# A change to a kernel

A Trainium2 kernel in raw Bass. Each change is traced through the code before it is run; then its result is given, and at the end why.

## The inputs

From the reference program:

~~~python
kernel_name = 'mk_conv_preact_d4_conv_nhwc64_99d737'
~~~

The reference program's inputs, by name, type and shape:

~~~text
x: float32 [4, 128, 64, 64]
L0_conv_W_in: float32 [256, 64]
L0_conv_conv_w: float32 [128, 4]
L0_conv_conv_b: float32 [128]
L0_conv_W_x: float32 [36, 128]
L0_conv_W_dt: float32 [128, 4]
L0_conv_b_dt: float32 [128]
L0_conv_A_log: float32 [128, 16]
L0_conv_Dp: float32 [128]
L0_conv_W_out: float32 [64, 128]
L1_conv_W_in: float32 [256, 64]
L1_conv_conv_w: float32 [128, 4]
L1_conv_conv_b: float32 [128]
L1_conv_W_x: float32 [36, 128]
L1_conv_W_dt: float32 [128, 4]
L1_conv_b_dt: float32 [128]
L1_conv_A_log: float32 [128, 16]
L1_conv_Dp: float32 [128]
L1_conv_W_out: float32 [64, 128]
L2_conv_conv_w: float32 [16, 128]
L2_conv_W1: float32 [3456, 3456]
L2_conv_b1: float32 [3456]
L2_conv_W2: float32 [3456, 3328]
L2_conv_b2: float32 [3328]
L2_conv_out_w: float32 [128, 13]
~~~

## The kernel

This version passes the check below. Parts that the changes do not touch are left out, as marked.

~~~python
import concourse.bass as bass
from concourse import mybir
from contextlib import ExitStack
fp32 = mybir.dt.float32
fp32r = mybir.dt.float32r
fp16 = mybir.dt.float16
bf16 = mybir.dt.bfloat16
ALU = mybir.AluOpType
ACT = mybir.ActivationFunctionType
AX = mybir.AxisListType
EXP_LN_TABLES = "natural_log_exp_and_others"
P = 128
B, T, N, F = 4, 128, 64, 64
PIX = N * F
G = F // 2
D = 128
S = 16
R = 4
TAPS = 4
BANK = 512
def wait(eng, sem, value):
    if isinstance(value, int) and value <= 0:
        return
    eng.wait_ge(sem, value)
class Memory:
    def __init__(self, nc, tag):
        self.nc, self.tag, self.stack = nc, tag, ExitStack()
    def __enter__(self):
        self.stack.__enter__()
        return self
    def __exit__(self, *e):
        return self.stack.__exit__(*e)
    def sb(self, name, shape, dt=fp32):
        return self.stack.enter_context(self.nc.sbuf_tensor(f"{self.tag}_{name}", shape, dt))
    def ps(self, name, shape, dt=fp32):
        return self.stack.enter_context(self.nc.psum_tensor(f"{self.tag}_{name}", shape, dt))
class Semaphores:
    def __init__(self, nc):
        self.nc, self.stack, self.taken = nc, ExitStack(), []
    def __call__(self, name):
        self.taken.append(self.stack.enter_context(self.nc.semaphore(name)))
# ... lines 42 to 48 left out
            def _(sp):
                for s in self.taken:
                    sp.sem_clear(s)
# ... lines 52 to 108 left out
            def _(pe):
                pe.wait_ge(s_chain, 1)
                nc.tensor.matmul(mean_ps[:, 0:B * G], C["mean_of_pairs"][:, :], pair_sum[:, :],
                                 start=True, stop=True).then_inc(s_mean, 1)
                pe.wait_ge(s_chain, 6)
                nc.tensor.matmul(var_ps[:, 0:B * G], C["mean_of_sums"][:, :], spread[:, :],
                                 start=True, stop=True).then_inc(s_var, 1)
            @block.scalar
            def _(act):
                act.wait_ge(s_chain, 7)
                nc.scalar.activation(root[:, :], var[:, :], ACT.Sqrt).then_inc(s_root, 1)
def mamba_weights(nc, sem, tag, W, C, M):
    with Memory(nc, tag + "w") as m:
# ... lines 122 to 142 left out
        with nc.Block() as block:
            @block.sync
            def _(sp):
                col = lambda a: a.rearrange("(p o) -> p o", o=1)
                sp.dma_start(w_in[:, :, :], W["W_in"].rearrange("(h p) f -> p h f", p=P)).then_inc(s_load, 16)
                sp.dma_start(cw[:, :], W["conv_w"]).then_inc(s_load, 16)
                sp.dma_start(wx[:, :], W["W_x"]).then_inc(s_load, 16)
                sp.dma_start(wdt[:, :], W["W_dt"]).then_inc(s_load, 16)
                sp.dma_start(wout[:, :], W["W_out"]).then_inc(s_load, 16)
                sp.dma_start(dp[:, :], col(W["Dp"])).then_inc(s_load, 16)
                sp.dma_start(M["conv_b"][:, :], col(W["conv_b"])).then_inc(s_load, 16)
                sp.dma_start(M["b_dt"][:, :], col(W["b_dt"])).then_inc(s_load, 16)
                sp.dma_start(M["A"][:, :], W["A_log"]).then_inc(s_load, 16)
            @block.scalar
            def _(act):
                act.wait_ge(s_load, 9 * 16)
                nc.scalar.activation(M["A"][:, :], M["A"][:, :], ACT.Exp).then_inc(s_exp, 1)
            @block.vector
            def _(dve):
                dve.wait_ge(s_load, 9 * 16)
                for k in range(TAPS):
                    back = TAPS - 1 - k
# ... lines 165 to 198 left out
def mamba_norm(nc, sem, tag, scale_g, bias_g, C, scale_c, bias_c):
    with Memory(nc, tag + "n") as m:
        rows = m.sb("rows", [1, 2, B, 2, F])
# ... lines 202 to 206 left out
            def _(dve):
                for k, src in enumerate((scale_g, bias_g)):
                    for copy in range(2):
                        for e in range(2):
                            nc.vector.tensor_copy(
                                rows[0:1, k, :, copy, :].rearrange("p b (g e) -> p b g e", e=2)[:, :, :, e],
                                src[0:1, :].rearrange("p (b g) -> p b g", b=B)).then_inc(s_rows, 1)
                dve.wait_ge(s_cols, 2 * B)
                for k, dst in enumerate((scale_c, bias_c)):
                    nc.vector.tensor_copy(dst[:, :].rearrange("p (b c) -> p b c", b=B),
                                          cols[:, k * B:(k + 1) * B].unsqueeze(2).to_broadcast([P, B, CHUNKS // B]))
            @block.tensor
            def _(pe):
                pe.wait_ge(s_rows, 8)
                for k in range(2):
                    for b in range(B):
                        nc.tensor.matmul(cols[:, k * B + b:k * B + b + 1],
                                         rows[0:1, k, b, :, :].rearrange("p c f -> p (c f)"),
                                         C["one"][0:1, 0:1], start=True, stop=True).then_inc(s_cols, 1)
CHUNK_N = 8
CHUNKS = B * N // CHUNK_N
COLS = CHUNK_N * F
# ... lines 229 to 236 left out
def mamba_layer(nc, sem, tag, X, C, M, scale_c, bias_c):
    c_dram = nc.dram_tensor(f"{tag}_c_rows", (2, S, TOK), fp32, kind="Internal").ap()
    with Memory(nc, tag) as m:
# ... lines 240 to 261 left out
        s_edge = sem(f"{tag}_edges_cleared")
# ... lines 263 to 294 left out
        s_x = sem(f"{tag}_x_updated")
        def half(h):
            return slice(h * HALF, (h + 1) * HALF)
        def load_xs(sp, n):
            wait(sp, s_turn, n)
            src = X[:, bass.ds(n * COLS, COLS)].rearrange("p (n f) -> p n f", f=F)
# ... lines 301 to 311 left out
        def pe_prep(pe, n, par, k):
# ... lines 313 to 320 left out
            if k in (1, 2):
# ... lines 322 to 324 left out
                src = xt[:, half(h)].rearrange("p (j t) -> p j t", t=T)
                dst = prep_ps[:, half(h)].rearrange("p (j t) -> p j t", t=T)
                for pair in range(2):
                    back = 2 * pair
# ... lines 329 to 426 left out
        def act_unit(act, c, par, s):
# ... lines 428 to 434 left out
            nc.scalar.activation(seq(decay[:, s % DECAYS, :]), seq(dt[:, par, :]), ACT.Exp,
                                 scale=M["A"][:, s:s + 1]).then_inc(s_decay, 1)
# ... lines 437 to 480 left out
        def pool_prep(pool, n, par, k):
# ... lines 482 to 490 left out
            if k == 13:
# ... lines 492 to 494 left out
                nc.gpsimd.tensor_tensor(dtu[:, par, :], dt[:, par, :], u[:, :], ALU.mult).then_inc(s_dtu, 1)
        def pool_product(pool, c, par, s):
# ... lines 497 to 499 left out
            nc.gpsimd.tensor_tensor(state[:, s % STATES, :], state[:, s % STATES, :], c_row[:, s % C_ROWS, :],
                                    ALU.mult).then_inc(s_hc, 1)
# ... lines 502 to 552 left out
        with nc.Block() as block:
            @block.sync
            def _(sp):
                sp.wait_ge(s_edge, 1)
                load_xs(sp, 0)
                load_xs(sp, 1)
                write_c(sp, 0, 0)
                for c in range(CHUNKS):
                    for k in range(S):
                        sp_unit(sp, c, c % 2, k, c < LAST)
                sp.wait_ge(s_xs, 32 * CHUNKS)
                sp.wait_ge(s_cw, 16 * CHUNKS)
                for i in range(C_ROWS):
                    sp.wait_ge(s_crow[i], 16 * CHUNKS * S // C_ROWS)
            @block.tensor
            def _(pe):
                for k in range(S):
                    pe_prep(pe, 0, 0, k)
                run(pe, pe_unit)
                for s in range(S - LAG, S):
                    pe_sum(pe, LAST, LAST % 2, s)
                pe_out(pe, LAST, False)
            @block.scalar
            def _(act):
                act.preload_act_table_set(EXP_LN_TABLES)
                for k in range(S):
                    act_prep(act, 0, 0, k)
                run(act, act_both)
            @block.vector
            def _(dve):
                for k in range(S):
                    dve_prep(dve, 0, 0, k)
                run(dve, dve_unit)
                dve_gate(dve, LAST, LAST % 2)
                dve_add(dve, LAST)
            @block.gpsimd
            def _(pool):
                nc.gpsimd.memset(xs[0:1, :, 1, :], 0.0).then_inc(s_edge, 1)
                nc.gpsimd.memset(zero[:, :], 0.0).then_inc(s_edge, 1)
                for slot in range(DECAYS):
                    nc.gpsimd.memset(decay[:, slot, :].rearrange("p (q t) -> p q t", t=T)[:, :, 0:1],
                                     0.0).then_inc(s_zero, 1)
                for k in range(S):
                    pool_prep(pool, 0, 0, k)
                run(pool, pool_unit)
                pool_product(pool, LAST, LAST % 2, S - 1)
GRID = 4
SIDE = N // GRID
L = SIDE * SIDE
ROWS = GRID * GRID * B
TOP = L // 10
OC = P // 10 + 1
HID = TOP * P + L
KT = HID // P
# ... lines 607 to 609 left out
ROWS_PER_BANK = 16
PAIRS_OF_PARTS = ((0, 0), (0, 1), (0, 2), (1, 0), (1, 1), (2, 0))
TERMS = len(PAIRS_OF_PARTS)
def top_blocks(nc, sem, tag, X, C, W, scale_g, bias_g):
    rec_dram = nc.dram_tensor(f"{tag}_rec", (3, 2, ROWS, WCOLS), bf16, kind="Internal").ap()
    with Memory(nc, tag) as m:
# ... lines 616 to 632 left out
        with Memory(nc, tag + "a") as a:
            xn = a.sb("xn", [P, B * PIX])
            shared = a.sb("shared", [P, HID])
            small = a.sb("small", [P, 3 * P])
# ... lines 637 to 641 left out
            keep = a.sb("keep", [ROWS, L])
# ... lines 643 to 659 left out
            s_load = sem(f"{tag}_small_loaded")
# ... lines 661 to 668 left out
            s_step = sem(f"{tag}_choice_step")
# ... lines 670 to 674 left out
            with nc.Block() as block:
                @block.sync
                def _(sp):
                    sp.dma_start(conv_w, W["conv_w"]).then_inc(s_load, 16)
                    sp.dma_start(out_w, W["out_w"]).then_inc(s_load, 16)
                    for i in range(WSLOTS):
                        load_tile(sp, i)
                @block.gpsimd
                def _(pool):
                    nc.gpsimd.memset(shift, 0.0).then_inc(s_clear, 1)
                @block.scalar
                def _(act):
                    act.preload_act_table_set(EXP_LN_TABLES)
                    act.wait_ge(s_score, 1)
                    nc.scalar.activation(ex[:, :], score_ps[0:ROWS, 0:L], ACT.Exp,
                                         accum_out=total[:, 0:1]).then_inc(s_exp, 1)
                    for i in range(0, ROWS // 2, 2):
                        act.wait_ge(s_xt, i + 1)
                        wait(act, s_feat, i - 1)
                        nc.scalar.activation(xt[:, i % 2 * 2:i % 2 * 2 + 2, :, :].rearrange("p a b c -> p (a b c)"),
                                             xt_ps[i % 2][:, :], ACT.Copy).then_inc(s_xtc[0], 1)
                @block.vector
                def _(dve):
                    n_step = [0]
                    def step(ins):
                        n_step[0] += 1
                        ins.then_inc(s_step, 1)
                        dve.wait_ge(s_step, n_step[0])
# ... lines 703 to 705 left out
                    nc.vector.tensor_tensor(out_left[:, :], out_w, out_bf[:, 0, :], ALU.subtract).then_inc(s_parts, 1)
# ... lines 707 to 709 left out
                    nc.vector.tensor_tensor(out_bf[:, 2, :], out_left[:, :], out_bf[:, 1, :], ALU.subtract).then_inc(s_parts, 1)
# ... lines 711 to 713 left out
                    for e in range(2):
                        for k, src in enumerate((scale_g, bias_g)):
                            nc.vector.tensor_copy(per_col[:, k, :].rearrange("p (g e) -> p g e", e=2)[:, :, e],
                                                  src[:, :]).then_inc(s_mul, 1)
# ... lines 718 to 726 left out
                    for n in range(B):
                        for i in range(GRID):
                            nc.vector.tensor_tensor(xn_v[:, i, n], x_v[:, i, n], col(0, n), ALU.mult).then_inc(s_mul, 1)
                    for n in range(B):
                        for i in range(GRID):
                            dve.wait_ge(s_mul, 4 + n * GRID + i + 1)
                            nc.vector.tensor_tensor(xn_v[:, i, n], xn_v[:, i, n], col(1, n), ALU.add).then_inc(s_xn, 1)
# ... lines 734 to 736 left out
                    src = prob[:, :]
                    for k in range(4):
                        step(nc.vector.max(best[:, k, :], src))
                        if k < 3:
                            step(nc.vector.match_replace(out=left[:, k % 2, :], in_to_replace=best[:, k, :],
                                                         in_values=src, imm_value=-1.0))
                            src = left[:, k % 2, :]
                    edge = best[:, (TOP - 1) // 8, (TOP - 1) % 8:(TOP - 1) % 8 + 1]
# ... lines 745 to 758 left out
                    nc.vector.tensor_tensor(keep[:, :], keep[:, :], prob[:, :], ALU.add).then_inc(s_pick, 1)
# ... lines 760 to 767 left out
                    for h in range(2):
# ... lines 769 to 771 left out
                        nc.vector.tensor_tensor(
                            picker[:, h, :, :], picker[:, h, :, :],
                            feat[:, KT - 2 + h, :].unsqueeze(2).to_broadcast([P, ROWS, TOP]), ALU.mult).then_inc(s_pick, 1)
# ... lines 775 to 780 left out
                    for q in range(4):
                        rows = slice(q * ROWS_PER_BANK, (q + 1) * ROWS_PER_BANK)
# ... lines 783 to 785 left out
                def _(pe):
# ... lines 787 to 817 left out
                    for i in range(ROWS // 2):
# ... lines 819 to 821 left out
                        for rr in range(2):
                            r = 2 * i + rr
                            q, at = divmod(r, ROWS_PER_BANK)
# ... lines 825 to 829 left out
        with Memory(nc, tag + "b") as b_:
# ... lines 831 to 847 left out
            s_kept = sem(f"{tag}_rec_written")
# ... lines 849 to 858 left out
            with nc.Block() as block:
                @block.sync
                def _(sp):
                    sp.dma_start(b1[:, :], W["b1"].rearrange("(o n) -> o n", o=1)).then_inc(s_bias, 16)
                    sp.dma_start(b2[:, :], W["b2"].rearrange("(o n) -> o n", o=1)).then_inc(s_bias, 16)
                    for i in range(WSLOTS, len(tiles)):
                        load_tile(sp, i)
                    for part, ready in ((0, s_high), (1, s_mid), (2, s_low)):
                        sp.wait_ge(ready, len(pieces(OUT)))
                        for c, width in ((0, WCOLS), (1, OUT - WCOLS)):
                            sp.dma_start(rec_dram[part, c, :, 0:width],
                                         rec[part][c * ROWS:(c + 1) * ROWS, 0:width]).then_inc(s_kept, 16)
                    sp.wait_ge(s_kept, 6 * 16)
                @block.tensor
                def _(pe):
# ... lines 874 to 894 left out
                    for j in range(16):
                        pe.wait_ge(s_relu, ready[j])
                        rows = P if 16 + j < KT else ROWS
# ... lines 898 to 905 left out
                def _(act):
                    act.wait_ge(s_used, 2 * KT)
                    for i, lo, hi, n in pieces(HID):
                        nc.scalar.activation(hidden[0:n, i * BANK + lo:i * BANK + hi], acc[i][0:n, lo:hi],
                                             ACT.Relu).then_inc(s_relu, 1)
                    act.wait_ge(s_used, 4 * KT)
                    for i, lo, hi, n in pieces(OUT):
                        nc.scalar.activation(rec[0][0:n, i * BANK + lo:i * BANK + hi], acc[i][0:n, lo:hi],
                                             ACT.Copy).then_inc(s_high, 1)
                    for x, (i, lo, hi, n) in enumerate(pieces(OUT)):
                        act.wait_ge(s_left, x + 1)
                        at = slice(i * BANK + lo, i * BANK + hi)
                        nc.scalar.activation(rec[1][0:n, at], rec_left[0:n, at], ACT.Copy).then_inc(s_mid, 1)
                @block.vector
                def _(dve):
# ... lines 921 to 928 left out
                    for x, (i, lo, hi, n) in enumerate(pieces(OUT)):
                        dve.wait_ge(s_high, max(y for y, piece in enumerate(pieces(OUT)) if piece[0] == i) + 1)
                        at = slice(i * BANK + lo, i * BANK + hi)
                        nc.vector.tensor_tensor(rec_left[0:n, at], acc[i][0:n, lo:hi], rec[0][0:n, at],
                                                ALU.subtract).then_inc(s_left, 1)
                    for x, (i, lo, hi, n) in enumerate(pieces(OUT)):
                        dve.wait_ge(s_left, x + 1)
                        dve.wait_ge(s_mid, x + 1)
                        at = slice(i * BANK + lo, i * BANK + hi)
                        nc.vector.tensor_tensor(rec[2][0:n, at], rec_left[0:n, at], rec[1][0:n, at],
                                                ALU.subtract).then_inc(s_low, 1)
        with Memory(nc, tag + "c") as c_:
# ... lines 941 to 945 left out
            with nc.Block() as block:
                @block.sync
                def _(sp):
                    for term, (copy, _) in enumerate(PAIRS_OF_PARTS):
                        for c, n in ((0, WCOLS // L), (1, OC - WCOLS // L)):
                            first = term * OC + c * (WCOLS // L)
                            sp.dma_start(grid[first:first + n, :].rearrange("o (r l) -> o r l", l=L),
                                         rec_dram[copy, c, :, 0:n * L].rearrange("r (o l) -> o r l", l=L)).then_inc(s_grid, 16)
                @block.tensor
                def _(pe):
                    pe.wait_ge(s_grid, 2 * TERMS * 16)
                    for i in range(ROWS // 2):
                        wait(pe, s_add, i - 7)
                        nc.tensor.matmul(acc[i % 8][:, :], out_wt[:, :], grid[:, i * BANK:(i + 1) * BANK],
                                         start=True, stop=True).then_inc(s_o, 1)
                @block.vector
                def _(dve):
                    Xv = X[:, :].rearrange("p (n h w) -> p n h w", n=B, h=N)
                    for i in range(ROWS // 2):
                        g, n = divmod(2 * i, B)
                        gi, gj = divmod(g, GRID)
                        dve.wait_ge(s_o, i + 1)
                        at = Xv[:, n:n + 2, gi * SIDE:(gi + 1) * SIDE, gj * SIDE:(gj + 1) * SIDE]
                        nc.vector.tensor_tensor(
                            at, at, acc[i % 8][:, :].rearrange("p (n h w) -> p n h w", n=2, h=SIDE), ALU.add).then_inc(s_add, 1)
# ... lines 971 to 999 stand in the diff
        quad = m.sb("quad", [P, N // 2 * G])
        four = m.sb("four", [P, N // 2 * G // 2])
        s_step = sem(f"{tag}_average_step")
        with nc.Block() as block:
            @block.vector
            def _(dve):
                n_step = [0]
                def step(ins):
                    n_step[0] += 1
                    ins.then_inc(s_step, 1)
                    dve.wait_ge(s_step, n_step[0])
                for b in range(B):
                    xv = X[:, b * PIX:(b + 1) * PIX].rearrange("p (q e) -> p q e", e=2)
                    rows = pair[:, :].rearrange("p (y e g) -> p y e g", e=2, g=G)
# ... lines 1014 to 1016 left out
                    per = lambda t: t[:, b * G:(b + 1) * G].unsqueeze(1).to_broadcast([P, N // 2, G])
                    step(nc.vector.tensor_tensor(pair[:, :], xv[:, :, 0], xv[:, :, 1], ALU.add))
                    step(nc.vector.tensor_tensor(qv, rows[:, :, 0, :], rows[:, :, 1, :], ALU.add))
                    step(nc.vector.scalar_tensor_tensor(qv, qv, 0.25, per(scale_g), ALU.mult, ALU.mult))
                    step(nc.vector.tensor_tensor(ov, qv, per(bias_g), ALU.add))
# ... lines 1022 to 1024 left out
                    step(nc.vector.tensor_tensor(four[:, :], o2[:, :, 0], o2[:, :, 1], ALU.add))
                    step(nc.vector.tensor_tensor(o4, f[:, :, 0, :], f[:, :, 1, :], ALU.add))
                    step(nc.vector.tensor_scalar(o4, o4, 0.25, None, ALU.mult))
def attention(nc, sem, tag, C, n, small, full, small_out):
    W = min(BANK, n)
    NB = n // W
    MT = n // P
    QT = n // P
    PARTS = min(2, NB)
    KEYS = n // PARTS
    PMT = KEYS // P
    EXPW = min(2 * BANK, KEYS)
    EXN = n // EXPW
    SLOTS = min(4, 2 * NB)
    G4 = MT // NB
    V = 2 * P + 16
# ... lines 1041 to 1048 stand in the diff
        s_sb = m.sb("s_sb", [P, 2, n])
        eh = m.sb("eh", [P, PARTS, KEYS], fp16)
        el = m.sb("el", [P, PARTS, KEYS], fp16)
        et = m.sb("et", [P, 2, 2 * PARTS, PMT, P], fp16)
        tile_max = m.sb("tile_max", [P, 2, NB])
        row_max = m.sb("row_max", [P, 1])
        shift = m.sb("shift", [P, 2])
        inv = m.sb("inv", [P, 2])
        low = m.sb("low", [P, 2, P])
        out = m.sb("out", [P, 2, P])
        s_ps = [m.ps(f"s_ps{i}", [P, BANK]) for i in range(SLOTS)]
        o_ps = [m.ps(f"o_ps{i}", [P, BANK]) for i in range(2)]
        t_ps = m.ps("t_ps", [P, BANK])
# ... lines 1062 to 1067 left out
        s_s = sem(f"{tag}_scores")
        s_copy = sem(f"{tag}_scores_copied")
        s_rmax = sem(f"{tag}_row_max")
        s_neg = sem(f"{tag}_shift_ready")
        s_eh = sem(f"{tag}_exp_high")
        s_e = sem(f"{tag}_exp_ready")
        s_el = sem(f"{tag}_exp_low")
        s_et = [sem(f"{tag}_exp_turned{i}") for i in range(2 * PARTS)]
        s_pv = sem(f"{tag}_values_added")
        s_inv = sem(f"{tag}_denominator_inverse")
        s_low = sem(f"{tag}_low_values_scaled")
# ... lines 1079 to 1084 stand in the diff
            count = b * BLOCKS + blk
            if b >= 2:
                wait(dve, s_s, (b - 1) * QT * NB)
                for part in range(PARTS):
                    wait(dve, s_vt[part], 32 * (b - 1))
            if full:
                rows = W // F
                src = X[:, b * PIX + blk * W:b * PIX + (blk + 1) * W].rearrange("p (h g e) -> p h g e", h=rows, e=2)
                x = xn[:, :]
                dst = x.rearrange("p (h g e) -> p h g e", h=rows, e=2)
                per = lambda t: t[:, b * G:(b + 1) * G].unsqueeze(1).unsqueeze(3).to_broadcast([P, rows, G, 2])
                wait(dve, s_xl, count)
                nc.vector.tensor_tensor(dst, src, per(scale_g), ALU.mult).then_inc(s_mul, 1)
                dve.wait_ge(s_mul, count + 1)
                nc.vector.tensor_tensor(dst, dst, per(bias_g), ALU.add).then_inc(s_xn, 1)
                dve.wait_ge(s_xn, count + 1)
            else:
                x = small[:, b, cols]
            nc.vector.tensor_copy(xh[:, b % 2, cols], x).then_inc(s_xh, 1)
            dve.wait_ge(s_xh, count + 1)
            nc.vector.tensor_tensor(xl[:, b % 2, cols], x, xh[:, b % 2, cols], ALU.subtract).then_inc(s_xl, 1)
# ... lines 1106 to 1109 left out
        def pe_scores(pe, b, i, par, kb):
            r = b * QT + i
            step = r * NB + kb
            if kb == 0:
                wait(pe, s_xl, (b + 1) * BLOCKS)
            wait(pe, s_copy, step + 1 - SLOTS)
            mine = bass.ds(i * P, P)
            keys = slice(kb * W, (kb + 1) * W)
# ... lines 1118 to 1121 left out
        def pe_values(pe, b, i, par, kb):
            r = b * QT + i
            for mt in range(kb * G4, (kb + 1) * G4):
                part, j = mt // PMT, mt % PMT
# ... lines 1126 to 1129 left out
                if j == 0:
                    wait(pe, s_vt[part], 32 * (b + 1))
# ... lines 1132 to 1144 left out
        def pe_turn(pe, b, i, par):
            r = b * QT + i
            wait(pe, s_out, r + 1)
            wait(pe, s_x, r)
            nc.tensor.transpose(t_ps[:, 0:P], out[:, par, :], C["ident"][:, :]).then_inc(s_ot, 1)
        def act_exp(act, b, i, par, j):
            r = b * QT + i
            part, off = j * EXPW // KEYS, j * EXPW % KEYS
            if j == 0:
                wait(act, s_neg, r + 1)
            if off == 0 and not is_first(b, i, 0):
                wait(act, s_et[(1 - par) * PARTS + part], turned_before(r, par))
            src = s_sb[:, par, j * EXPW:(j + 1) * EXPW]
            nc.scalar.activation(eh[:, part, off:off + EXPW], src, ACT.Exp, bias=shift[:, par:par + 1]).then_inc(s_eh, 1)
            nc.scalar.activation(src, src, ACT.Exp, bias=shift[:, par:par + 1]).then_inc(s_e, 1)
        def act_low(act, b, i, par):
# ... lines 1161 to 1163 left out
            nc.scalar.activation(low[:, par, :], o_ps[par][:, 0:P], ACT.Copy, scale=inv[:, par:par + 1]).then_inc(s_low, 1)
        def pool_low(pool, b, i, par, j):
            r = b * QT + i
            part, off = j * EXPW // KEYS, j * EXPW % KEYS
            wait(pool, s_eh, r * EXN + j + 1)
            wait(pool, s_e, r * EXN + j + 1)
            if off == 0 and not is_first(b, i, 0):
                wait(pool, s_et[(1 - par) * PARTS + part], turned_before(r, par))
            nc.gpsimd.tensor_tensor(el[:, part, off:off + EXPW], s_sb[:, par, j * EXPW:(j + 1) * EXPW],
                                    eh[:, part, off:off + EXPW], ALU.subtract).then_inc(s_el, 1)
        def dve_scores(dve, b, i, par, kb):
            r = b * QT + i
            wait(dve, s_s, r * NB + kb + 1)
            if not is_first(b, i, 1):
                wait(dve, s_el, (r - 2) * EXN + kb * W // EXPW + 1)
            nc.vector.tensor_scalar(s_sb[:, par, kb * W:(kb + 1) * W], s_ps[(par * NB + kb) % SLOTS][:, 0:W], 0.0, None,
                                    ALU.add, ALU.max, accum_out=tile_max[:, par, kb:kb + 1]).then_inc(s_copy, 1)
        def dve_shift(dve, b, i, par):
            r = b * QT + i
            wait(dve, s_copy, (r + 1) * NB)
            wait(dve, s_neg, r)
            nc.vector.tensor_reduce(row_max[:, :], tile_max[:, par, :], axis=AX.X, op=ALU.max).then_inc(s_rmax, 1)
# ... lines 1186 to 1188 left out
            nc.vector.tensor_scalar(shift[:, par:par + 1], row_max[:, :], -1.0, SHIFT_UP, ALU.mult,
                                    ALU.add).then_inc(s_neg, 1)
        def dve_inverse(dve, b, i, par):
            r = b * QT + i
            wait(dve, s_pv, (r + 1) * PARTS)
            nc.vector.reciprocal(inv[:, par:par + 1], o_ps[par][:, 2 * P:2 * P + 1]).then_inc(s_inv, 1)
        def dve_out(dve, b, i, par):
            r = b * QT + i
            wait(dve, s_low, r + 1)
            wait(dve, s_ot, r - 1)
            nc.vector.scalar_tensor_tensor(out[:, par, :], o_ps[par][:, P:2 * P], inv[:, par:par + 1], low[:, par, :],
                                           ALU.mult, ALU.add).then_inc(s_out, 1)
        def dve_update(dve, b, i, par):
            r = b * QT + i
            wait(dve, s_ot, r + 1)
            if full:
# ... lines 1205 to 1211 stand in the diff
            if not isinstance(i, int):
                return b, i - lag, (par + lag) % 2
            r = b * QT + i - lag
            return (r // QT, r % QT, r % 2) if 0 <= r < B * QT else None
        INVERSE_AT, OUT_AT, TURN_AT, UPDATE_AT = 0, min(1, NB - 1), min(2, NB - 1), min(4, NB - 1)
        def pe_slot(pe, b, i, par):
            now, values, done = (behind(b, i, par, k) for k in (0, 2, 3))
            for kb in range(NB):
                if now:
                    pe_scores(pe, *now, kb)
                if values:
                    pe_values(pe, *values, kb)
                if done and kb == TURN_AT:
                    pe_turn(pe, *done)
        def act_slot(act, b, i, par):
            exps, done = (behind(b, i, par, k) for k in (1, 3))
            for j in range(EXN):
                if exps:
                    act_exp(act, *exps, j)
                if done and j == 0:
                    act_low(act, *done)
# ... lines 1233 to 1237 left out
        def dve_slot(dve, b, i, par):
            now, done = (behind(b, i, par, k) for k in (0, 3))
            for kb in range(NB):
                if done and kb == INVERSE_AT:
                    dve_inverse(dve, *done)
                if now:
                    dve_scores(dve, *now, kb)
                if now and kb == NB - 1:
                    dve_shift(dve, *now)
                if done and kb == OUT_AT:
# ... lines 1248 to 1253 stand in the diff
                        stage(dve, b + 1, blk)
        def slots(eng, slot):
            for b in range(B):
                for i in range(LEAD):
                    slot(eng, b, i, i % 2)
                if QT > LEAD:
                    with eng.Fori(LEAD // 2, QT // 2) as k:
                        slot(eng, b, 2 * k, 0)
                        slot(eng, b, 2 * k + 1, 1)
            for i in range(3):
                slot(eng, B, i, i % 2)
# ... lines 1265 to 1272 stand in the diff
                            ready = r * EXN + (part + 1) * EXN // PARTS
                            wait(sp, s_pv, (r - 2) * PARTS + part + 1)
                            wait(sp, s_eh, ready)
                            sp.dma_start_transpose(et[:, 0, slot, :, :], eh[:, part, :]).then_inc(s_et[slot], 16)
                            wait(sp, s_el, ready)
                            sp.dma_start_transpose(et[:, 1, slot, :, :], el[:, part, :]).then_inc(s_et[slot], 16)
                            if i == 0:
                                wait(sp, s_xl, (b + 1) * BLOCKS)
                                wait(sp, s_pv, (r - 1) * PARTS + part + 1)
                                tiles = slice(part * PMT, (part + 1) * PMT)
                                keys = slice(part * KEYS, (part + 1) * KEYS)
                                sp.dma_start_transpose(vt[:, tiles, 0:P], xl[:, b % 2, keys]).then_inc(s_vt[part], 16)
                                sp.dma_start_transpose(vt[:, tiles, P:2 * P], xh[:, b % 2, keys]).then_inc(s_vt[part], 16)
            @block_.tensor
            def _(pe):
                slots(pe, pe_slot)
            @block_.scalar
            def _(act):
                act.preload_act_table_set(EXP_LN_TABLES)
                slots(act, act_slot)
            @block_.vector
            def _(dve):
                nc.vector.memset(vt[:, :, 2 * P:2 * P + 1], 1.0).then_inc(s_one, 1)
                for blk in range(BLOCKS):
                    stage(dve, 0, blk)
                slots(dve, dve_slot)
# ... lines 1299 to 1340 stand in the diff
    s_x = sem("x_loaded")
    with Memory(nc, "constants") as m:
        pick = m.sb("pick", [P, S * P])
        with nc.Block() as block:
            @block.sync
            def _(sp):
                for b in range(B):
                    sp.dma_start(X[:, b * PIX:(b + 1) * PIX], x[b].rearrange("t n f -> t (n f)")).then_inc(s_x, 16)
                sp.wait_ge(s_x, B * 16)
            @block.vector
            def _(dve):
                nc.vector.memset(C["mean_of_pairs"][:, :], 1.0 / (2 * P))
                nc.vector.memset(C["mean_of_sums"][:, :], 1.0 / (P * 2 * N))
                nc.vector.memset(C["one"][:, :], 1.0)
                dve.wait_ge(s_done, 3)
                nc.vector.tensor_copy(C["pick"][:, :], pick[:, :])
            @block.gpsimd
            def _(pool):
                nc.gpsimd.memset(C["ident"][:, :], 0.0).then_inc(s_set, 1)
                nc.gpsimd.memset(pick[:, :], 0.0).then_inc(s_set, 1)
                pool.wait_ge(s_set, 2)
                nc.gpsimd.affine_select(out=C["ident"][:, :], in_=C["ident"][:, :], compare_op=ALU.not_equal, fill=1.0,
                                        base=0, pattern=[[-1, P]], channel_multiplier=1).then_inc(s_done, 1)
                rows = pick[:, :].rearrange("k (s m) -> k s m", m=P)
                for part in range(2):
                    if part:
                        pool.wait_ge(s_done, part + 1)
                    nc.gpsimd.affine_select(out=rows, in_=rows, compare_op=ALU.not_equal, fill=1.0,
                                            base=-BLOCK * part, pattern=[[-1, S], [0, P]],
                                            channel_multiplier=1).then_inc(s_done, 1)
def store_x(nc, sem, X, out):
    s = sem("x_stored")
    with nc.Block() as block:
        @block.sync
        def _(sp):
            for b in range(B):
                sp.dma_start(out[b].rearrange("t n f -> t (n f)"), X[:, b * PIX:(b + 1) * PIX]).then_inc(s, 16)
            sp.wait_ge(s, B * 16)
def program(nc, ins, out):
    stack = ExitStack()
    with stack:
        def sem(name):
            return stack.enter_context(nc.semaphore(name))
        def sb(name, shape, dt=fp32):
            return stack.enter_context(nc.sbuf_tensor(name, shape, dt))
        X = sb("X", [P, B * PIX])
        C = {"ident": sb("ident", [P, P]), "mean_of_pairs": sb("mean_of_pairs", [P, P]),
             "mean_of_sums": sb("mean_of_sums", [P, P]), "one": sb("one", [P, P])}
        scale_g = sb("scale_g", [P, B * G])
        bias_g = sb("bias_g", [P, B * G])
        with Memory(nc, "mamba") as m:
            C["pick"] = m.sb("pick", [P, S * P], fp32r)
            constants(nc, sem, C, ins["x"], X)
            for layer in range(2):
                tag = f"l{layer}"
                with Memory(nc, tag + "m") as lm, Semaphores(nc) as sem_l:
                    M = {"w_u": lm.sb("w_u", [P, 2 * D]), "w_z": lm.sb("w_z", [P, D]), "w_dt": lm.sb("w_dt", [P, D]),
# ... lines 1398 to 1403 left out
                    W = {k: ins[f"L{layer}_conv_{k}"] for k in
                         ("W_in", "conv_w", "conv_b", "W_x", "W_dt", "b_dt", "A_log", "Dp", "W_out")}
                    mamba_weights(nc, sem_l, tag, W, C, M)
                    group_norm_stats(nc, sem_l, tag + "g", X, C, scale_g, bias_g)
                    mamba_norm(nc, sem_l, tag, scale_g, bias_g, C, scale_c, bias_c)
                    mamba_layer(nc, sem_l, tag, X, C, M, scale_c, bias_c)
        group_norm_stats(nc, sem, "l2g", X, C, scale_g, bias_g)
        top_blocks(nc, sem, "l2", X, C, {k: ins[f"L2_conv_{k}"] for k in
                   ("conv_w", "W1", "b1", "W2", "b2", "out_w")}, scale_g, bias_g)
        group_norm_stats(nc, sem, "l3g", X, C, scale_g, bias_g)
        attend(nc, sem, "l3", X, C, scale_g, bias_g)
        store_x(nc, sem, X, out)
def kernel(**inputs):
# ... lines 1417 to 1420 left out
    arrays, ins = {}, {}
    for name, a in inputs.items():
        a = np.ascontiguousarray(a)
        arrays[f"in_{name}"] = a
        ins[name] = nc.dram_tensor(f"in_{name}", a.shape, mybir.dt.from_np(a.dtype), kind="ExternalInput").ap()
# ... lines 1426 to 1428 left out
~~~

## The check

Each version is built for the chip and then run in the instruction-level simulator with its race detector on. The run must end, and the outputs must be finite and agree with the reference within bounds. A version can fail by a data race, a semaphore race, a deadlock, NaN or inf, wrong values, a read of memory that it has not written, or a refusal by the build. The simulator fills memory that was never written with NaN and refuses most reads of bytes that still belong to an earlier tile. The race detector takes semaphore waits and drains, with what follows from them, as order. Queue order serves between TensorE's matmuls and transposes, except in the row-tile case below; on another engine it does not order a compute instruction's write after an earlier compute instruction's read, whatever the distance. It also counts as data races, when nothing orders them, two engines on one PSUM bank and 32-partition quadrant, reads included; two matmuls from different row tiles of one tiling mode into one bank and quadrant; and two Pool instructions in which different Q7 cores both read or both write the same 16 partitions, the cores being counted from each operand's start partition. A wait on an engine's compute instruction covers its earlier compute instructions. Most reads of SBUF or PSUM bytes last written under another tensor's name are refused, padding included.

## Change 1, to the kernel above

~~~diff
--- before.py
+++ after.py
@@ -971,29 +971,40 @@
 SHIFT_UP = 10.0
 def attend(nc, sem, tag, X, C, scale_g, bias_g):
     n2, n4 = PIX // 4, PIX // 16
-    kept = {2: nc.dram_tensor(f"{tag}_kept2", (P, B * n2), fp32, kind="Internal").ap(),
-            4: nc.dram_tensor(f"{tag}_kept4", (P, B * n4), fp32, kind="Internal").ap()}
+    size = {k: (N // k + 2) ** 2 for k in (2, 4)}
+    kept = {k: nc.dram_tensor(f"{tag}_kept{k}", (P, B, size[k]), fp32, kind="Internal").ap() for k in (2, 4)}
     with Memory(nc, tag + "p") as pm:
         pooled = {2: pm.sb("pool2", [P, B, n2]), 4: pm.sb("pool4", [P, B, n4])}
-        result = {2: pm.sb("out2", [P, B, n2]), 4: pm.sb("out4", [P, B, n4])}
+        result = {k: pm.sb(f"out{k}", [P, B, size[k]]) for k in (2, 4)}
         average(nc, sem, tag, X, pooled, scale_g, bias_g)
         for scale, n in ((4, n4), (2, n2)):
             attention(nc, sem, f"{tag}s{scale}", C, n, pooled[scale], None, result[scale])
-        move(nc, sem, tag + "keep", [(kept[k], result[k][:, :, :].rearrange("p b n -> p (b n)")) for k in (2, 4)])
-    attention(nc, sem, f"{tag}s1", C, PIX, None, (X, scale_g, bias_g), None)
-    with Memory(nc, tag + "q") as pm:
-        result = {2: pm.sb("out2", [P, B, n2]), 4: pm.sb("out4", [P, B, n4])}
-        move(nc, sem, tag + "back", [(result[k][:, :, :].rearrange("p b n -> p (b n)"), kept[k]) for k in (2, 4)])
-        for scale in (2, 4):
-            enlarge(nc, sem, f"{tag}e{scale}", X, result[scale], scale)
-def move(nc, sem, tag, pairs):
-    s = sem(f"{tag}_moved")
+        keep(nc, sem, tag, kept, result)
+    attention(nc, sem, f"{tag}s1", C, PIX, None, (X, scale_g, bias_g, kept), None)
+def keep(nc, sem, tag, kept, result):
+    s_side = sem(f"{tag}_sides_copied")
+    s_edge = sem(f"{tag}_ends_copied")
+    s_kept = sem(f"{tag}_small_kept")
     with nc.Block() as block:
+        @block.vector
+        def _(dve):
+            views = []
+            for k in (4, 2):
+                w = N // k
+                view = result[k][:, :, :].rearrange("p b (y x) -> p b y x", x=w + 2)
+                views.append((w, view))
+                for to, at in ((0, 1), (w + 1, w)):
+                    nc.vector.tensor_copy(view[:, :, 1:w + 1, to], view[:, :, 1:w + 1, at]).then_inc(s_side, 1)
+            for n, (w, view) in enumerate(views):
+                dve.wait_ge(s_side, 2 * n + 2)
+                for to, at in ((0, 1), (w + 1, w)):
+                    nc.vector.tensor_copy(view[:, :, to, :], view[:, :, at, :]).then_inc(s_edge, 1)
         @block.sync
         def _(sp):
-            for dst, src in pairs:
-                sp.dma_start(dst, src).then_inc(s, 16)
-            sp.wait_ge(s, 16 * len(pairs))
+            for n, k in enumerate((4, 2)):
+                sp.wait_ge(s_edge, 2 * n + 2)
+                sp.dma_start(kept[k], result[k][:, :, :]).then_inc(s_kept, 16)
+            sp.wait_ge(s_kept, 32)
 def average(nc, sem, tag, X, pooled, scale_g, bias_g):
     with Memory(nc, tag + "v") as m:
         pair = m.sb("pair", [P, N * G])
@@ -1041,8 +1052,16 @@
     LEAD = min(4, QT)
     with Memory(nc, tag) as m:
         if full:
-            X, scale_g, bias_g = full
+            X, scale_g, bias_g, kept = full
             xn = m.sb("xn", [P, W])
+            W2, W4 = N // 2 + 2, N // 4 + 2
+            small2 = m.sb("small2", [P, W2 * W2])
+            small4 = m.sb("small4", [P, W4 * W4])
+            part2 = m.sb("part2", [P, 2, W2])
+            tall2 = m.sb("tall2", [P, 2, W2])
+            step4 = m.sb("step4", [P, 1, W4])
+            tall4 = m.sb("tall4", [P, 2, W4])
+            side4 = m.sb("side4", [P, 2, 2, N // 4])
         xh = m.sb("xh", [P, 2, n], fp16)
         xl = m.sb("xl", [P, 2, n], fp16)
         vt = m.sb("vt", [P, MT, V], fp16)
@@ -1079,6 +1098,16 @@
         s_out = sem(f"{tag}_normalised")
         s_ot = sem(f"{tag}_output_turned")
         s_x = sem(f"{tag}_x_updated")
+        s_small = sem(f"{tag}_small_loaded")
+        s_part2 = sem(f"{tag}_half_size_part")
+        s_tall2 = sem(f"{tag}_half_size_rows")
+        s_mid2 = sem(f"{tag}_half_size_middle_added")
+        s_side2 = sem(f"{tag}_half_size_sides_added")
+        s_step4 = sem(f"{tag}_quarter_size_step")
+        s_tall4 = sem(f"{tag}_quarter_size_rows")
+        s_side4 = sem(f"{tag}_quarter_size_sides")
+        s_mid4 = sem(f"{tag}_quarter_size_middle_added")
+        s_band = sem(f"{tag}_band_added")
         BLOCKS = n // W
         def stage(dve, b, blk):
             cols = slice(blk * W, (blk + 1) * W)
@@ -1205,7 +1234,71 @@
                 at = X[:, bass.ds(i * P + b * PIX, P)]
                 nc.vector.tensor_tensor(at, at, t_ps[:, 0:P], ALU.add).then_inc(s_x, 1)
             else:
-                nc.vector.tensor_copy(small_out[:, b, bass.ds(i * P, P)], t_ps[:, 0:P]).then_inc(s_x, 1)
+                w = {PIX // 4: N // 2, PIX // 16: N // 4}[n]
+                rows = P // w
+                to = small_out[:, b, bass.ds((i * rows + 1) * (w + 2) + 1, rows * (w + 2))]
+                nc.vector.tensor_copy(to.rearrange("p (y x) -> p y x", x=w + 2)[:, :, 0:w],
+                                      t_ps[:, 0:P].rearrange("p (y x) -> p y x", x=w)).then_inc(s_x, 1)
+        def dve_band(dve, b, i, e, kb):
+            r = b * QT + i
+            rows = X[:, bass.ds(i * P + b * PIX, P)]
+            x2 = rows.rearrange("p (y x s) -> p y x s", y=2, s=2)
+            x4 = rows.rearrange("p (y x s) -> p y x s", y=2, s=4)
+            w2, w4 = N // 2, N // 4
+            if kb == 1:
+                if isinstance(i, int) and i == 0:
+                    wait(dve, s_small, 32 * (b + 1))
+                wait(dve, s_tall2, r)
+                near = small2[:, bass.ds(i * W2, 3 * W2)].rearrange("p (y x) -> p y x", x=W2)
+                nc.vector.tensor_scalar(part2[:, :, :], near[:, 0:3:2, :], 0.25, None, ALU.mult).then_inc(s_part2, 1)
+                wait(dve, s_tall4, 2 * r)
+                near = small4[:, bass.ds((i - e) * (W4 // 2), 3 * W4)].rearrange("p (y x) -> p y x", x=W4)
+                nc.vector.tensor_tensor(step4[:, :, :], near[:, 2 * e:2 * e + 1, :], near[:, 1:2, :],
+                                        ALU.subtract).then_inc(s_step4, 1)
+            if kb == 2:
+                wait(dve, s_part2, r + 1)
+                wait(dve, s_side2, 2 * r)
+                mid = small2[:, bass.ds((i + 1) * W2, W2)].unsqueeze(1).to_broadcast([P, 2, W2])
+                nc.vector.scalar_tensor_tensor(tall2[:, :, :], mid, 0.75, part2[:, :, :],
+                                               ALU.mult, ALU.add).then_inc(s_tall2, 1)
+                wait(dve, s_step4, r + 1)
+                wait(dve, s_mid4, r)
+                wait(dve, s_side4, 2 * r)
+                mid = small4[:, bass.ds((i - e) * (W4 // 2) + W4, W4)]
+                for y, share in enumerate((0.125, 0.375) if e else (0.375, 0.125)):
+                    nc.vector.scalar_tensor_tensor(tall4[:, y, :], step4[:, 0, :], share, mid,
+                                                   ALU.mult, ALU.add).then_inc(s_tall4, 1)
+            if kb == 3:
+                wait(dve, s_tall2, r + 1)
+                mid = tall2[:, :, 1:w2 + 1].unsqueeze(3).to_broadcast([P, 2, w2, 2])
+                nc.vector.scalar_tensor_tensor(x2, mid, 0.75, x2, ALU.mult, ALU.add).then_inc(s_mid2, 1)
+                wait(dve, s_tall4, 2 * r + 2)
+                wait(dve, s_band, 2 * r)
+                for to in range(2):
+                    nc.vector.tensor_tensor(side4[:, to, :, :], tall4[:, :, 2 * to:2 * to + w4], tall4[:, :, 1:w4 + 1],
+                                            ALU.subtract).then_inc(s_side4, 1)
+            if kb == 4:
+                wait(dve, s_mid2, r + 1)
+                for to in range(2):
+                    nc.vector.scalar_tensor_tensor(x2[:, :, :, to], tall2[:, :, 2 * to:2 * to + w2], 0.25, x2[:, :, :, to],
+                                                   ALU.mult, ALU.add).then_inc(s_side2, 1)
+            if kb == 5:
+                wait(dve, s_side2, 2 * r + 2)
+                mid = tall4[:, :, 1:w4 + 1].unsqueeze(3).to_broadcast([P, 2, w4, 4])
+                nc.vector.tensor_tensor(x4, x4, mid, ALU.add).then_inc(s_mid4, 1)
+            if kb == 6:
+                wait(dve, s_mid4, r + 1)
+                wait(dve, s_side4, 2 * r + 2)
+                sides = side4[:, :, :, :].rearrange("p s y x -> p y x s")
+                for at, share in ((slice(0, 4, 3), 0.375), (slice(1, 3), 0.125)):
+                    nc.vector.scalar_tensor_tensor(x4[:, :, :, at], sides, share, x4[:, :, :, at],
+                                                   ALU.mult, ALU.add).then_inc(s_band, 1)
+        def bands(b, i, par):
+            if not full or b == B:
+                return []
+            if not isinstance(i, int):
+                return [(b, i, par)]
+            return {0: [], 1: [(b, 0, 0)], 2: [(b, 1, 1)], 3: [(b, 2, 0), (b, 3, 1)]}[i]
         def is_first(b, i, upto):
             return isinstance(i, int) and b * QT + i <= upto
         def behind(b, i, par, lag):
@@ -1248,6 +1341,8 @@
                     dve_out(dve, *done)
                 if done and kb == UPDATE_AT:
                     dve_update(dve, *done)
+                for band in bands(b, i, par):
+                    dve_band(dve, *band, kb)
             if isinstance(i, int) and b + 1 < B:
                 for blk in range(BLOCKS):
                     if blk * LEAD // BLOCKS == i:
@@ -1265,8 +1360,16 @@
         with nc.Block() as block_:
             @block_.sync
             def _(sp):
+                def load_small(b):
+                    wait(sp, s_band, 2 * b * QT)
+                    for tile, k in ((small2, 2), (small4, 4)):
+                        sp.dma_start(tile[:, :], kept[k][:, b, :]).then_inc(s_small, 16)
+                if full:
+                    load_small(0)
                 for b in range(B):
                     for i in range(QT):
+                        if full and i == QT - 1 and b + 1 < B:
+                            load_small(b + 1)
                         r, par = b * QT + i, i % 2
                         for part in range(PARTS):
                             slot = par * PARTS + part
@@ -1299,42 +1402,6 @@
             @block_.gpsimd
             def _(pool):
                 slots(pool, pool_slot)
-def enlarge(nc, sem, tag, X, small, scale):
-    w = N // scale
-    half = scale // 2
-    far = [(half - k - 0.5) / scale for k in range(half)]
-    with Memory(nc, tag) as m:
-        part = m.sb("part", [P, N * w])
-        tall = m.sb("tall", [P, N * w])
-        wide = m.sb("wide", [P, N * N])
-        s_step = sem(f"{tag}_resize_step")
-        with nc.Block() as block:
-            @block.vector
-            def _(dve):
-                n_step = [0]
-                def done(ins):
-                    n_step[0] += 1
-                    ins.then_inc(s_step, 1)
-                def stretch(src, dst, tmp):
-                    for k, weight in enumerate(far):
-                        done(nc.vector.tensor_scalar(tmp, src, weight, None, ALU.mult))
-                        dve.wait_ge(s_step, n_step[0])
-                        for phase, at, by, edge in ((k, slice(1, w), slice(0, w - 1), 0),
-                                                    (scale - 1 - k, slice(0, w - 1), slice(1, w), w - 1)):
-                            done(nc.vector.scalar_tensor_tensor(dst[:, at, phase, :], src[:, at, :], 1.0 - weight,
-                                                                tmp[:, by, :], ALU.mult, ALU.add))
-                            done(nc.vector.tensor_copy(dst[:, edge, phase, :], src[:, edge, :]))
-                        dve.wait_ge(s_step, n_step[0])
-                for b in range(B):
-                    src = small[:, b, :].rearrange("p (h w) -> p h w", w=w)
-                    stretch(src, tall[:, :].rearrange("p (h s w) -> p h s w", s=scale, w=w),
-                            part[:, 0:w * w].rearrange("p (h w) -> p h w", w=w))
-                    stretch(tall[:, :].rearrange("p (h w) -> p w h", w=w),
-                            wide[:, :].rearrange("p (h w s) -> p w s h", w=w, s=scale),
-                            part[:, :].rearrange("p (h w) -> p w h", w=w))
-                    xb = X[:, b * PIX:(b + 1) * PIX]
-                    done(nc.vector.tensor_tensor(xb, xb, wide[:, :], ALU.add))
-                    dve.wait_ge(s_step, n_step[0])
 def constants(nc, sem, C, x, X):
     s_set = sem("constants_set")
     s_done = sem("constants_done")
~~~

### Trace

1. The hunks, in order.
   - `attend`: `kept` becomes DRAM `[P, B, size[k]]`, with size 34² = 1156 and 18² = 324. `result` is padded to match. `move` is replaced by `keep`, and `kept` is passed to the full attention.
   - `keep`: new s_side, s_edge and s_kept; copies of border columns, then border rows, then two DMAs.
   - `attention` tiles: small2, small4, part2, tall2, step4, tall4, side4.
   - Ten new semaphores.
   - `dve_update` else branch: writes the padded layout. New `dve_band` and `bands`.
   - `dve_slot`: calls `dve_band` inside the `kb` loop.
   - sync block: `load_small`.
   - `enlarge` is removed.

2. Does the padded store stay in bounds? For n = 1024, w = 32 and rows = 4. The last tile, i = 7, starts at 29·34+1 = 987 and spans 136, ending at 1123 ≤ 1156. For n = 256, w = 16 and rows = 8. Tile i = 1 starts at 9·18+1 = 163 and spans 144, ending at 307 ≤ 324. The write takes columns 0..w of each run, so it fills interior cells only. In bounds.

3. Who writes the border bytes before `kept` is stored? The `s_side` copies fill columns 0 and w+1 of rows 1..w. `dve.wait_ge(s_side, 2 * n + 2)` then precedes the full-width copies of rows 1 and w into rows 0 and w+1. The corners therefore come from finished column writes. The DMA waits for `s_edge` 2, then 4, and the block ends on `s_kept` 32. Every padded cell has a writer, and this closes.

4. Does the full attention still fit? Bytes per partition:
   - X 65536, C 2048, scale and bias 1024: 68608.
   - xn 2048, small2 4624, small4 1296, part2 272, tall2 272, step4 72, tall4 144, side4 256: 77592.
   - xh and xl 32768: 110360. vt 32·272·2 = 17408: 127768.
   - s_sb 32768: 160536. eh and el 16384: 176920. et 32768: 209688.
   - tile_max 64, row_max 4, shift 8, inv 8, low 1024, out 1024: 211820.

   The Trainium skill, on its SBUF page, gives about 208 KiB usable. That leaves about 1,000 bytes, and rounding the small tiles up to 32 bytes costs about 200. The listed tiles fit.

5. Are the band operands legal and in range? For i = 31, small2 starts at 31·34 = 1054 and takes 102, ending at 1156. small4 with e = 1 starts at 30·9 = 270 and takes 54, ending at 324. Both end exactly at the tile. The new vector operations read and write SBUF with partition plus at most three free dimensions. Nothing here is refused by the page rules.

6. When does `load_small` run? For b = 0 it comes first, before the transposes, with `wait(sp, s_band, 0)` skipped. Two DMAs bring `s_small` to 32, and band 0 asks for 32. For b + 1 it is issued at i = 31 after `s_band` reaches 2·(b+1)... the call is `load_small(b + 1)`, so the threshold is 2·(b+1)·32, i.e. 64 for the first. Whether SP can afford that wait matters only if the bands of batch 0 complete.

7. First trips of the bands. For the small attentions `if not full or b == B` gives `[]`. In the full one QT = 32, NB = 8 and LEAD = 4.
   - Slot 0 has no band.
   - Slot 1 runs band 0. At kb 1, `wait(dve, s_tall2, r)` has r = 0 and is skipped. At kb 2, tall2 is written and `s_tall2` is 1, while `s_tall4` is 2. kb 3 to 6 raise s_mid2 to 1, s_side4 to 2, s_side2 to 2, s_mid4 to 1 and s_band to 2.
   - Slot 2 runs band 1 with r = 1. At kb 1 it waits for s_tall2 ≥ 1 and s_tall4 ≥ 2, both met. kb 2 raises s_tall2 to 2 and s_tall4 to 4.

   The reuse of part2 and step4 between these two bands is ordered by those waits.

8. Slot 3 returns `[(b, 2, 0), (b, 3, 1)]`. Are these run one after the other or interleaved? The call stands at the body level of `for kb in range(NB):`, as `for band in bands(b, i, par): dve_band(dve, *band, kb)`. The band loop is inside the kb loop. The vector queue at kb = 1 is therefore band 2's kb 1 step followed by band 3's kb 1 step; kb = 2 of either comes later.

9. The values there, for b = 0:
   - Band 2, r = 2: `wait(dve, s_tall2, 2)` is met. It writes part2, then waits for s_tall4 ≥ 4, also met, and writes step4.
   - Band 3, r = 3: `wait(dve, s_tall2, 3)`. `s_tall2` stands at 2.

   Who can supply the third increment? The sole increment is on the `tall2` write under `if kb == 2`, on the vector engine. Band 2's copy of it stands after this wait in the same queue. No other engine raises `s_tall2`. `wait` drops only integers ≤ 0, and 3 is issued.

10. Could the engine pass the wait and reach band 2's kb 2 step? The Trainium skill's PSUM page calls the ScalarE/VectorE/GpSimdE queues strict FIFO, so the later tall2 write cannot overtake the wait. The vector engine stops in slot 3 of batch 0. The others then stall behind it: TensorE on s_copy, ScalarE on s_neg, SP on transposes whose inputs never come. The stop does not depend on timing.

11. Does a race come before it? Band 0's in-place x2 and x4 writes are chained by s_mid2, s_side2 and s_mid4. Earlier stage reads of X are covered by stage's own `s_xn` and `s_xh` waits. The X update for tile 0 is at kb 4 of slot 3, beyond the stop. No unordered pair is seen in what executes.

12. Weighing: space and bounds hold on the printed lines, and the border is written before use. The certain fault is the interleaving of bands 2 and 3 in slot 3, where band 3 needs an increment queued behind it on its own engine. The forecast is a hang, met on every schedule in the first batch of the full-size attention.

Verdict before the run: it deadlocks (chance of passing: 3 in 100).

### Result

The version was refused by the build.

~~~text
AssertionError: scalar_tensor_tensor: in0 lowers to [[68, 128], [34, 2], [1, 32], [0, 2]], which has 3 free dimensions of more than one element; the compiler back end takes at most two besides the partition dimension (contiguous dimensions merge: slice or rearrange the operand so that they do, or issue one scalar_tensor_tensor per outer index) (the compiler back end: "ScalarTensorTensor instruction requires 2D or 3D inputs")
  line 1401, in _: slots(dve, dve_slot)
  line 1353, in slots: slot(eng, b, i, i % 2)
  line 1345, in dve_slot: dve_band(dve, *band, kb)
  line 1274, in dve_band: nc.vector.scalar_tensor_tensor(x2, mid, 0.75, x2, ALU.mult, ALU.add).then_inc(s_mid2, 1)
~~~

## Trying a fix

The build refuses `scalar_tensor_tensor(x2, mid, 0.75, x2, ...)` at kb 3. Its `mid` keeps [34, 2], [1, 32] and [0, 2]: the row step 34 is not 32, so rows and columns cannot merge, and the repeat of two cannot merge either. Step 5 allowed three free dimensions; this instruction takes two. The change added that line. One instruction per row supplies the legal shape and doubles `s_mid2`'s count. The other printed calls merge: at kb 6, [16, 2], [1, 16] become one dimension, as do [64, 2], [4, 16]. Behind the refusal stands step 9's hang: slot 3 interleaves bands 2 and 3. Every band must finish before its successor's kb 1, so one band per slot, each in its own, is the smallest cure.

~~~diff
--- before.py
+++ after.py
@@ -1271,6 +1271,8 @@
             if kb == 3:
                 wait(dve, s_tall2, r + 1)
-                mid = tall2[:, :, 1:w2 + 1].unsqueeze(3).to_broadcast([P, 2, w2, 2])
-                nc.vector.scalar_tensor_tensor(x2, mid, 0.75, x2, ALU.mult, ALU.add).then_inc(s_mid2, 1)
+                for y in range(2):
+                    mid = tall2[:, y, 1:w2 + 1].unsqueeze(2).to_broadcast([P, w2, 2])
+                    nc.vector.scalar_tensor_tensor(x2[:, y, :, :], mid, 0.75, x2[:, y, :, :],
+                                                   ALU.mult, ALU.add).then_inc(s_mid2, 1)
                 wait(dve, s_tall4, 2 * r + 2)
                 wait(dve, s_band, 2 * r)
@@ -1279,5 +1281,5 @@
                                             ALU.subtract).then_inc(s_side4, 1)
             if kb == 4:
-                wait(dve, s_mid2, r + 1)
+                wait(dve, s_mid2, 2 * r + 2)
                 for to in range(2):
                     nc.vector.scalar_tensor_tensor(x2[:, :, :, to], tall2[:, :, 2 * to:2 * to + w2], 0.25, x2[:, :, :, to],
@@ -1297,7 +1299,5 @@
             if not full or b == B:
                 return []
-            if not isinstance(i, int):
-                return [(b, i, par)]
-            return {0: [], 1: [(b, 0, 0)], 2: [(b, 1, 1)], 3: [(b, 2, 0), (b, 3, 1)]}[i]
+            return [(b, i, par)]
         def is_first(b, i, upto):
             return isinstance(i, int) and b * QT + i <= upto
~~~

Each row's operand now has two free dimensions, and kb 4 waits for both increments. Band r finds its predecessor's counts complete in slot r. Band 0 of a later batch now waits for `s_small` in slot 0; SP issues that load once slot 31 has raised `s_band`, before the transposes of tile 31, so no cycle appears. The remaining risks are another refused operand and an ordering fault on a left-out line; both look smaller than the two faults removed. Chance of passing: 80 in 100.

The patched version passed the check.

The run confirms both edits together, and neither was tested alone; no chip ran the patched version. It cures the fault. Given up is the slot without a band that stood before band 0 in each batch. "Every band must finish before its successor's kb 1" is false: within a batch that step needs only the predecessor's kb 2. "The other printed calls merge" is too wide: kb 4's `tall2` slices stay at two free dimensions.

## Why change 1 failed

The rule comes from the message: after contiguous dimensions merge, this instruction takes at most two free dimensions of more than one element, and a broadcast of step 0 counts as one. Before the change `enlarge` kept to it by looping over phases, so that each call took `dst[:, at, phase, :]` and the repeat never entered an operand. The new line put the repeat into one.

On a chip. The build refuses this version, so no program exists and nothing reaches a chip.

The trace in hindsight. Step 5 went wrong: "partition plus at most three free dimensions. Nothing here is refused by the page rules." It assumed that three free dimensions suit `scalar_tensor_tensor` and lowered no operand. The printed passing lines hint at the limit: `qv, 0.25, per(scale_g)` uses at most two free dimensions, and `enlarge` looped over phases, while the broadcast in `stage` with three free dimensions stands in `tensor_tensor`.

Steps 8 to 10 follow from the code: band 3's `wait(dve, s_tall2, r)` needs 3, and band 2's increment is queued behind it. That could only arise after a build, so step 12's forecast that this version hangs is false, and no run shows the hang. The patched version does not have it, since each slot runs one band.

Step 6 breaks off at 2·(b+1) but corrects itself in the same sentence: `load_small(b + 1)` with b = 0 waits for 2·1·32 = 64, as it says.

To carry over. When a change adds a broadcast or strided operand to `scalar_tensor_tensor`, write its lowered step and count list, merge contiguous dimensions, and count those left that hold more than one element. Do so before studying the schedule, because a refusal at build comes before any hang.
